# Projection stage: normalised rows split into two bf16 halves and transposed by DMA instead of by the matrix engine, with matching changes to the weight-magnitude sums, output ring and buffers

A Trainium2 kernel in raw Bass for eight cores, reviewed for correctness before it was run.

## The reference

~~~python
import numpy as np
import jax
import jax.numpy as jnp
def _softmax(x, axis=-1):
    return jax.nn.softmax(x, axis=axis)
def _gelu(x):
    return jax.nn.gelu(x, approximate=True)
def _silu(x):
    return jax.nn.silu(x)
def _sigmoid(x):
    return jax.nn.sigmoid(x)
def _layernorm(x, axis=-1, eps=1e-5):
    m = jnp.mean(x, axis=axis, keepdims=True)
    v = jnp.var(x, axis=axis, keepdims=True)
    return (x - m) / jnp.sqrt(v + eps)
def _scatter_add(tgt, idx, src, axis=0):
    return tgt.at[idx].add(src)
def _segment_sum(src, seg, n):
    return jax.ops.segment_sum(src, seg, n)
kernel_name = 'mk_seq_preln_d1_jaxref_2048_0dc755'
def setup_inputs(seed: int = 0):
    np.random.seed(seed)
    _w = jnp.asarray
    def _L0_attn_setup():
        import jax, jax.numpy as jnp
        import numpy as np
        B, T, DM = (2, 4096, 2048)
        H, HKV, HD, CHUNK = (16, 4, 128, 128)
        N_REP = H // HKV
        def _chunked_attention(q, k, v):
            b, h, tq, d = q.shape
            tk = k.shape[2]
            n_chunks = tk // CHUNK
            scale = 1.0 / np.sqrt(d).astype(np.float32)
            k_chunks = k.reshape(b, h, n_chunks, CHUNK, d).transpose(2, 0, 1, 3, 4)
            v_chunks = v.reshape(b, h, n_chunks, CHUNK, d).transpose(2, 0, 1, 3, 4)
            starts = (jnp.arange(n_chunks) * CHUNK).astype(jnp.int32)
            q_pos = jnp.arange(tq)[:, None]
            def step(carry, xs):
                m, s, o = carry
                kc, vc, st = xs
                scores = scale * jnp.einsum('bhqd,bhkd->bhqk', q, kc)
                k_pos = st + jnp.arange(CHUNK)[None, :]
                mask = k_pos > q_pos
                scores = jnp.where(mask[None, None], -jnp.inf, scores)
                chunk_max = scores.max(axis=-1)
                new_max = jnp.maximum(m, chunk_max)
                exp_new = jnp.exp(scores - new_max[..., None])
                chunk_sum = exp_new.sum(axis=-1)
                scale_prev = jnp.exp(m - new_max)
                new_sum = scale_prev * s + chunk_sum
                new_out = scale_prev[..., None] * o + jnp.einsum('bhqk,bhkd->bhqd', exp_new, vc)
                return ((new_max, new_sum, new_out), None)
            init = (jnp.full((b, h, tq), -jnp.inf, jnp.float32), jnp.zeros((b, h, tq), jnp.float32), jnp.zeros((b, h, tq, d), jnp.float32))
            (m, s, o), _ = jax.lax.scan(step, init, (k_chunks, v_chunks, starts))
            return o / s[..., None]
        key = jax.random.key(seed)
        ks = jax.random.split(key, 5)
        s = 0.02
        return {'x': jax.random.normal(ks[0], (B, T, DM), jnp.float32), 'wq': jax.random.normal(ks[1], (DM, H * HD), jnp.float32) * s, 'wk': jax.random.normal(ks[2], (DM, HKV * HD), jnp.float32) * s, 'wv': jax.random.normal(ks[3], (DM, HKV * HD), jnp.float32) * s, 'wo': jax.random.normal(ks[4], (H * HD, DM), jnp.float32) * s}
    _L0_attn_in = _L0_attn_setup()
    def _L0_ffn_setup():
        import jax, jax.numpy as jnp
        import numpy as np
        EPS = 1e-05
        def _quant_weight(w):
            scale = jnp.mean(jnp.abs(w)) + EPS
            wq = jnp.clip(jnp.round(w / scale), -1.0, 1.0)
            return (wq, scale)
        def _quant_act(x):
            s = jnp.max(jnp.abs(x), axis=-1, keepdims=True) / 127.0 + EPS
            xq = jnp.clip(jnp.round(x / s), -128.0, 127.0)
            return (xq, s)
        def _qlinear(x, w):
            wq, ws = _quant_weight(w)
            xq, xs = _quant_act(x)
            y = jnp.einsum('bsi,oi->bso', xq, wq)
            return y * xs * ws
        key = jax.random.key(seed)
        k1, k2, k3, k4 = jax.random.split(key, 4)
        H, I = (2048, 8192)
        x = jax.random.normal(k1, (4, 4096, H), dtype=jnp.float32)
        w_gate = jax.random.normal(k2, (I, H), dtype=jnp.float32) * (1.0 / np.sqrt(H))
        w_up = jax.random.normal(k3, (I, H), dtype=jnp.float32) * (1.0 / np.sqrt(H))
        w_down = jax.random.normal(k4, (H, I), dtype=jnp.float32) * (1.0 / np.sqrt(I))
        return {'x': x, 'w_gate': w_gate, 'w_up': w_up, 'w_down': w_down}
    _L0_ffn_in = _L0_ffn_setup()
    _d = {
        "L0_attn_x": _L0_attn_in["x"],
        "L0_attn_wq": _L0_attn_in["wq"],
        "L0_attn_wk": _L0_attn_in["wk"],
        "L0_attn_wv": _L0_attn_in["wv"],
        "L0_attn_wo": _L0_attn_in["wo"],
        "L0_ffn_w_gate": _L0_ffn_in["w_gate"],
        "L0_ffn_w_up": _L0_ffn_in["w_up"],
        "L0_ffn_w_down": _L0_ffn_in["w_down"],
    }
    _x0 = _d["L0_attn_x"]
    _d["L0_attn_x"] = jax.random.normal(jax.random.fold_in(jax.random.key(seed), 1), (2, 4096, 2048), dtype=_x0.dtype)
    del _x0
    return _d
def reference(L0_attn_x, L0_attn_wq, L0_attn_wk, L0_attn_wv, L0_attn_wo, L0_ffn_w_gate, L0_ffn_w_up, L0_ffn_w_down):
    def _L0_attn_ref(x, wq, wk, wv, wo):
        import jax, jax.numpy as jnp
        import numpy as np
        B, T, DM = (2, 4096, 2048)
        H, HKV, HD, CHUNK = (16, 4, 128, 128)
        N_REP = H // HKV
        def _chunked_attention(q, k, v):
            b, h, tq, d = q.shape
            tk = k.shape[2]
            n_chunks = tk // CHUNK
            scale = 1.0 / np.sqrt(d).astype(np.float32)
            k_chunks = k.reshape(b, h, n_chunks, CHUNK, d).transpose(2, 0, 1, 3, 4)
            v_chunks = v.reshape(b, h, n_chunks, CHUNK, d).transpose(2, 0, 1, 3, 4)
            starts = (jnp.arange(n_chunks) * CHUNK).astype(jnp.int32)
            q_pos = jnp.arange(tq)[:, None]
            def step(carry, xs):
                m, s, o = carry
                kc, vc, st = xs
                scores = scale * jnp.einsum('bhqd,bhkd->bhqk', q, kc)
                k_pos = st + jnp.arange(CHUNK)[None, :]
                mask = k_pos > q_pos
                scores = jnp.where(mask[None, None], -jnp.inf, scores)
                chunk_max = scores.max(axis=-1)
                new_max = jnp.maximum(m, chunk_max)
                exp_new = jnp.exp(scores - new_max[..., None])
                chunk_sum = exp_new.sum(axis=-1)
                scale_prev = jnp.exp(m - new_max)
                new_sum = scale_prev * s + chunk_sum
                new_out = scale_prev[..., None] * o + jnp.einsum('bhqk,bhkd->bhqd', exp_new, vc)
                return ((new_max, new_sum, new_out), None)
            init = (jnp.full((b, h, tq), -jnp.inf, jnp.float32), jnp.zeros((b, h, tq), jnp.float32), jnp.zeros((b, h, tq, d), jnp.float32))
            (m, s, o), _ = jax.lax.scan(step, init, (k_chunks, v_chunks, starts))
            return o / s[..., None]
        b, t, _ = x.shape
        q = (x @ wq).reshape(b, t, H, HD)
        k = (x @ wk).reshape(b, t, HKV, HD)
        v = (x @ wv).reshape(b, t, HKV, HD)
        k = jnp.repeat(k, N_REP, axis=2)
        v = jnp.repeat(v, N_REP, axis=2)
        q = q.transpose(0, 2, 1, 3)
        k = k.transpose(0, 2, 1, 3)
        v = v.transpose(0, 2, 1, 3)
        out = _chunked_attention(q, k, v)
        out = out.transpose(0, 2, 1, 3).reshape(b, t, H * HD)
        return out @ wo
    def _L0_ffn_ref(x, w_gate, w_up, w_down):
        import jax, jax.numpy as jnp
        import numpy as np
        EPS = 1e-05
        def _quant_weight(w):
            scale = jnp.mean(jnp.abs(w)) + EPS
            wq = jnp.clip(jnp.round(w / scale), -1.0, 1.0)
            return (wq, scale)
        def _quant_act(x):
            s = jnp.max(jnp.abs(x), axis=-1, keepdims=True) / 127.0 + EPS
            xq = jnp.clip(jnp.round(x / s), -128.0, 127.0)
            return (xq, s)
        def _qlinear(x, w):
            wq, ws = _quant_weight(w)
            xq, xs = _quant_act(x)
            y = jnp.einsum('bsi,oi->bso', xq, wq)
            return y * xs * ws
        gate = jax.nn.silu(_qlinear(x, w_gate))
        up = _qlinear(x, w_up)
        return _qlinear(gate * up, w_down)
    x = L0_attn_x
    x = x + _L0_attn_ref(_layernorm(x, axis=-1), L0_attn_wq, L0_attn_wk, L0_attn_wv, L0_attn_wo)
    x = x + _L0_ffn_ref(_layernorm(x, axis=-1), L0_ffn_w_gate, L0_ffn_w_up, L0_ffn_w_down)
    return x
~~~

## The kernel before

This version passed the check below.

Parts that the change does not touch are left out, as marked.

~~~python
import numpy as np
from contextlib import ExitStack
import concourse.bass as bass
import concourse.mybir as mybir
from concourse.bass_utils import run_bass_kernel_spmd
from concourse.alu_op_type import AluOpType as OP
F32 = mybir.dt.float32
BF16 = mybir.dt.bfloat16
I32 = mybir.dt.int32
AF = mybir.ActivationFunctionType
AX = mybir.AxisListType.X
B, T, DM = 2, 4096, 2048
H, KVH, HD = 16, 4, 128
NREP = H // KVH
CH = 512
NCH = T // CH
KCH = DM // 128
SCALE = float(1.0 / np.sqrt(np.float32(HD)))
NEG = -1.0e30
EPS = 1e-5
FI = 8192
NTOK = 1024
NT = NTOK // 128
def build_nc():
    nc = bass.Bass("TRN2", target_bir_lowering=False)
    ctx = ExitStack()
    TE, VE, SE, SY, GP = nc.tensor, nc.vector, nc.scalar, nc.sync, nc.gpsimd
    def dram(name, shape, dt, kind):
        return nc.dram_tensor(name, shape, dt, kind=kind).ap()
    d_xq = dram("xq_rows", [NTOK, DM], F32, "ExternalInput")
    d_xkv = dram("x_kv", [T, DM], F32, "ExternalInput")
    d_wq = dram("wq", [DM, DM], F32, "ExternalInput")
    d_wk = dram("wk", [DM, KVH * HD], F32, "ExternalInput")
    d_wv = dram("wv", [DM, KVH * HD], F32, "ExternalInput")
    d_wo = dram("wo", [DM, DM], F32, "ExternalInput")
    d_wgT = dram("wgT", [DM, FI], F32, "ExternalInput")
    d_wuT = dram("wuT", [DM, FI], F32, "ExternalInput")
    d_wdT = dram("wdT", [FI, DM], F32, "ExternalInput")
    d_mask = dram("mask", [128, CH], BF16, "ExternalInput")
    d_ident = dram("ident", [128, 128], BF16, "ExternalInput")
    d_identf = dram("identf", [128, 128], F32, "ExternalInput")
    d_out = dram("out", [NTOK, DM], F32, "ExternalOutput")
    d_h = dram("h_spill", [FI // 128, 128, NTOK], F32, "Internal")
    d_rsp = dram("res_spill", [NTOK, DM], F32, "Internal")
    d_q = [dram(f"q_spill{x}", [H, 128, NTOK], BF16, "Internal") for x in "hl"]
    d_k = [dram(f"k_spill{x}", [KVH, 128, T], BF16, "Internal") for x in "hl"]
    d_v = [dram(f"v_spill{x}", [T, KVH * HD], BF16, "Internal") for x in "hl"]
    d_o = [dram(f"o_spill{x}", [NT, KVH, 128, NREP * 128], BF16, "Internal") for x in "hl"]
    def sem(name):
        return ctx.enter_context(nc.semaphore(name))
    def sb(stack, name, shape, dt):
        return stack.enter_context(nc.sbuf_tensor(name, shape, dt))
    def ps(stack, name, shape, dt):
        return stack.enter_context(nc.psum_tensor(name, shape, dt))
    pbar = sem("pbar")
    bars = [0]
    def barrier():
        bars[0] += 5
        TE.drain().then_inc(pbar, 1)
        VE.drain().then_inc(pbar, 1)
        SE.drain().then_inc(pbar, 1)
        GP.drain().then_inc(pbar, 1)
        SY.drain().then_inc(pbar, 1)
        TE.wait_ge(pbar, bars[0])
        VE.wait_ge(pbar, bars[0])
        SE.wait_ge(pbar, bars[0])
        GP.wait_ge(pbar, bars[0])
        SY.wait_ge(pbar, bars[0])
    ident_s = sb(ctx, "ident_s", [128, 128], BF16)
    identf_s = sb(ctx, "identf_s", [128, 128], F32)
    eps_s = sb(ctx, "eps_s", [128, 1], F32)
    wacc = sb(ctx, "wacc", [128, 192], F32)
    wsml = sb(ctx, "wsml", [128, 16], F32)
    fin = sb(ctx, "fin", [128, 16], F32)
    s_cst, s_eps = sem("cst"), sem("eps")
    abs_src = []
    for d in (d_wgT, d_wuT, d_wdT):
        for r in range(d.shape[0] // 128):
            for c in range(d.shape[1] // 2048):
                abs_src.append(d[r * 128:(r + 1) * 128, c * 2048:(c + 1) * 2048])
    abs_in = [sem("abs_in0"), sem("abs_in1")]
    abs_done = sem("abs_done")
    def abs_load(a, buf):
        SE.dma_start(out=buf[:, (a % 2) * 2048:(a % 2 + 1) * 2048],
                     in_=abs_src[a]).then_inc(abs_in[a % 2], 16)
    def abs_sum(a, buf):
        sl = buf[:, (a % 2) * 2048:(a % 2 + 1) * 2048]
        SE.wait_ge(abs_in[a % 2], 16 * (a // 2 + 1))
        SE.activation(sl, sl, AF.Abs, accum_out=wacc[:, a:a + 1]).then_inc(abs_done, 1)
    ABS_P = 96
    NCI = 10
    groups = [(ci, gi) for ci in range(NCI) for gi in range(16 if ci < 2 else 8)]
    NG = len(groups)
    first_group = [groups.index((ci, 0)) for ci in range(NCI)] + [NG]
    quads_in = [[] for _ in range(NG)]
    tiles_in = [[] for _ in range(NG)]
    for ci in range(1, NCI):
        n = first_group[ci] - first_group[ci - 1]
        for x in range(16):
            s = first_group[ci - 1] + x * (n - 1) // 16
            quads_in[s].append(16 * ci + x)
            if x % 4 == 0:
                tiles_in[s].append(4 * ci + x // 4)
    def stage_p():
        st = ExitStack()
        x_sb = sb(st, "x_sb", [128, 2 * DM], F32)
        lnt = [[sb(st, f"lnt{x}{i}", [128, KCH * CH], BF16) for i in range(2)] for x in "hl"]
        wk = [sb(st, f"wk{x}", [128, KCH * 512], BF16) for x in "hl"]
        wv = [sb(st, f"wv{x}", [128, KCH * 512], BF16) for x in "hl"]
        wf = sb(st, "wf", [128, 2 * 2048], F32)
        wq = [sb(st, f"wq{x}", [128, 2 * 2048], BF16) for x in "hl"]
        og = [sb(st, f"og{x}", [128, 3 * 512], BF16) for x in "hl"]
        ab = sb(st, "ab", [128, 2 * 2048], F32)
        bn6 = sb(st, "bn6", [128, 2 * 24], F32)
        bn2 = sb(st, "bn2", [128, 2 * 2], F32)
        std = sb(st, "std", [128, 2], F32)
        rst = sb(st, "rst", [128, 2], F32)
        tb = [ps(st, f"tb{i}", [128, 512], F32) for i in range(4)]
        pb = [ps(st, f"pb{i}", [128, 512], F32) for i in range(4)]
        x_in = [sem("x_in0"), sem("x_in1")]
        x_free, ln_var, ln_std, ln_y = sem("x_free"), sem("ln_var"), sem("ln_std"), sem("ln_y")
        t_done, t_hi, t_lo = sem("t_done"), sem("t_hi"), sem("t_lo")
        w_in = [sem("w_in0"), sem("w_in1")]
        w_hi, w_lo = sem("w_hi"), sem("w_lo")
        g_done, p_hi, p_lo = sem("g_done"), sem("p_hi"), sem("p_lo")
        o_st = [sem(f"o_st{i}") for i in range(3)]
        items = []
        item_of_q = {}
        for gq in range(32):
            item_of_q[gq] = len(items)
            items.append(("q", gq))
            if 8 <= gq < 16:
                items.append(("kv", gq - 8))
        kv_items_done = max(i for i, x in enumerate(items) if x[0] == "kv") + 1
        def items_for(gq):
            if gq >= 32:
                return []
            i = item_of_q[gq]
            return [i, i + 1] if 8 <= gq < 16 else [i]
        def item_dst(i, x):
            kind, n = items[i]
            if kind == "q":
                return wq[x][:, (n % 2) * 2048:(n % 2 + 1) * 2048]
            w = (wk, wv)[n // 4][x]
            return w[:, (n % 4) * 2048:(n % 4 + 1) * 2048]
        def tile_rows(j):
            return d_xq[j * 128:(j + 1) * 128, :] if j < 8 else d_xkv[(j - 8) * 128:(j - 7) * 128, :]
        def sync():
            def load_x(j):
                if j >= 2:
                    SY.wait_ge(x_free, j - 1)
                SY.dma_start(out=x_sb[:, (j % 2) * DM:(j % 2 + 1) * DM],
                             in_=tile_rows(j)).then_inc(x_in[j % 2], 16)
            def load_w(i):
                kind, n = items[i]
                if i >= 2:
                    SY.wait_ge(w_lo, i - 1)
                dst = wf[:, (i % 2) * 2048:(i % 2 + 1) * 2048]
                if kind == "q":
                    h = n % 16
                    SY.dma_start(out=dst.rearrange("p (k c) -> p k c", k=16),
                                 in_=d_wq[:, h * 128:(h + 1) * 128].rearrange(
                                     "(k p) c -> p k c", p=128)).then_inc(w_in[i % 2], 16)
                else:
                    src = (d_wk, d_wv)[n // 4]
                    SY.dma_start(out=dst.rearrange("p (k c) -> p k c", k=4),
                                 in_=src[(n % 4) * 512:(n % 4 + 1) * 512, :].rearrange(
                                     "(k p) c -> p k c", p=128)).then_inc(w_in[i % 2], 16)
            def store(g):
                ci, gi = groups[g]
                SY.wait_ge(p_lo, g + 1)
                for x in range(2):
                    if ci < 2:
                        dst = d_q[x][gi, :, ci * 512:(ci + 1) * 512]
                    elif gi < 4:
                        dst = d_k[x][gi, :, (ci - 2) * 512:(ci - 1) * 512]
                    else:
                        r0 = (ci - 2) * 512 + (gi - 4) * 128
                        dst = d_v[x][r0:r0 + 128, :]
                    SY.dma_start(out=dst, in_=og[x][:, (g % 3) * 512:(g % 3 + 1) * 512]
                                 ).then_inc(o_st[g % 3], 16)
            load_x(0)
            load_x(1)
            SY.dma_start(out=identf_s[:, :], in_=d_identf).then_inc(s_cst, 16)
            SY.dma_start(out=ident_s[:, :], in_=d_ident).then_inc(s_cst, 16)
            load_w(0)
            load_x(2)
            load_x(3)
            for g in range(NG):
                if g == 0:
                    for j in tiles_in[0]:
                        load_x(j)
                    for i in items_for(1):
                        load_w(i)
                else:
                    store(g - 1)
                if g + 1 < NG:
                    for j in tiles_in[g + 1]:
                        load_x(j)
                for i in items_for(g + 2):
                    load_w(i)
            store(NG - 1)
            for i in range(3):
                SY.wait_ge(o_st[i], 32 * ((NG - i + 2) // 3))
        def tensor():
            def turn(q):
                j, qd = divmod(q, 4)
                TE.wait_ge(ln_y, j + 1)
                if q >= 4:
                    TE.wait_ge(t_lo, q - 3)
                for k in range(4):
                    c = (j % 2) * DM + (qd * 4 + k) * 128
                    t = TE.transpose(tb[q % 4][:, k * 128:(k + 1) * 128], x_sb[:, c:c + 128],
                                     identf_s[:, :])
                t.then_inc(t_done, 1)
                if qd == 3:
                    TE.wait_ge(t_done, q + 1)
                    TE.nop().then_inc(x_free, 1)
            TE.wait_ge(s_cst, 32)
            for q in range(16):
                turn(q)
            for g, (ci, gi) in enumerate(groups):
                if gi == 0:
                    TE.wait_ge(t_lo, 16 * (ci + 1))
                if ci < 2:
                    TE.wait_ge(w_lo, item_of_q[g] + 1)
                elif g == 32:
                    TE.wait_ge(w_lo, kv_items_done)
                if g >= 4:
                    TE.wait_ge(p_lo, g - 3)
                xh, xl = lnt[0][ci % 2], lnt[1][ci % 2]
                out = pb[g % 4][:, :]
                for k in range(KCH):
                    a, z = (k == 0), (k == KCH - 1)
                    ks = slice(k * 512, (k + 1) * 512)
                    if gi < 4 or ci < 2:
                        if ci < 2:
                            c = (g % 2) * 2048 + k * 128
                            wh, wl = wq[0][:, c:c + 128], wq[1][:, c:c + 128]
                        else:
                            c = k * 512 + gi * 128
                            wh, wl = wk[0][:, c:c + 128], wk[1][:, c:c + 128]
                        TE.matmul(out, wh, xh[:, ks], start=a, stop=False)
                        TE.matmul(out, wh, xl[:, ks], start=False, stop=False)
                        t = TE.matmul(out, wl, xh[:, ks], start=False, stop=z)
                    else:
                        c = k * 512 + (gi - 4) * 128
                        TE.matmul(out, xh[:, c:c + 128], wv[0][:, ks], start=a, stop=False)
                        TE.matmul(out, xh[:, c:c + 128], wv[1][:, ks], start=False, stop=False)
                        t = TE.matmul(out, xl[:, c:c + 128], wv[0][:, ks], start=False, stop=z)
                t.then_inc(g_done, 1)
                for q in quads_in[g]:
                    turn(q)
        def quad_dst(q, x):
            j, qd = divmod(q, 4)
            ci, t = divmod(j, 4)
            v = lnt[x][ci % 2][:, qd * 2048:(qd + 1) * 2048]
            return v.rearrange("p (k c) -> p k c", k=4)[:, :, t * 128:(t + 1) * 128]
        def quad_src(q):
            return tb[q % 4][:, :].rearrange("p (k c) -> p k c", k=4)
        def scalar():
            def root(j):
                c = j % 2
                SE.wait_ge(ln_var, j + 1)
                SE.activation(std[:, c:c + 1], bn2[:, 2 * c + 1:2 * c + 2], AF.Sqrt,
                              bias=eps_s[:, 0:1], scale=1.0).then_inc(ln_std, 1)
            def quad_hi(q):
                ci = q // 16
                SE.wait_ge(t_done, q + 1)
                if q % 16 == 0 and ci >= 2:
                    SE.wait_ge(g_done, first_group[ci - 1])
                SE.copy(quad_dst(q, 0), quad_src(q)).then_inc(t_hi, 1)
            def weight_hi(i):
                kind, n = items[i]
                SE.wait_ge(w_in[i % 2], 16 * (i // 2 + 1))
                if kind == "q" and n >= 2:
                    SE.wait_ge(g_done, n - 1)
                SE.copy(item_dst(i, 0), wf[:, (i % 2) * 2048:(i % 2 + 1) * 2048]).then_inc(w_hi, 1)
            SE.wait_ge(s_eps, 1)
            abs_load(0, ab)
            for j in range(4):
                root(j)
                if j == 0:
                    weight_hi(0)
                for qd in range(4):
                    quad_hi(4 * j + qd)
            for g in range(NG):
                for i in items_for(g + 1):
                    weight_hi(i)
                for j in tiles_in[g]:
                    root(j)
                if g < ABS_P:
                    if g >= 1:
                        SE.wait_ge(abs_done, g)
                    abs_load(g + 1, ab) if g + 1 < ABS_P else None
                    abs_sum(g, ab)
                SE.wait_ge(g_done, g + 1)
                if g >= 3:
                    SE.wait_ge(o_st[g % 3], 32 * (g // 3))
                SE.copy(og[0][:, (g % 3) * 512:(g % 3 + 1) * 512],
                        pb[g % 4][:, :]).then_inc(p_hi, 1)
                for q in quads_in[g]:
                    quad_hi(q)
        def vector():
            def norm(j):
                c = j % 2
                x = x_sb[:, c * DM:(c + 1) * DM]
                VE.wait_ge(x_in[c], 16 * (j // 2 + 1))
                for k in range(4):
                    VE.bn_stats(bn6[:, 24 * c + 6 * k:24 * c + 6 * (k + 1)],
                                x_sb[:, c * DM + 512 * k:c * DM + 512 * (k + 1)])
                VE.drain()
                VE.bn_aggr(bn2[:, 2 * c:2 * c + 2], bn6[:, 24 * c:24 * (c + 1)]).then_inc(ln_var, 1)
                VE.wait_ge(ln_std, j + 1)
                VE.reciprocal(rst[:, c:c + 1], std[:, c:c + 1])
                VE.drain()
                VE.tensor_scalar(x, x, bn2[:, 2 * c:2 * c + 1], rst[:, c:c + 1],
                                 op0=OP.subtract, op1=OP.mult).then_inc(ln_y, 1)
            def quad_lo(q):
                VE.wait_ge(t_hi, q + 1)
                VE.tensor_tensor(quad_dst(q, 1), quad_src(q), quad_dst(q, 0),
                                 op=OP.subtract).then_inc(t_lo, 1)
            def weight_lo(i):
                VE.wait_ge(w_hi, i + 1)
                VE.tensor_tensor(item_dst(i, 1), wf[:, (i % 2) * 2048:(i % 2 + 1) * 2048],
                                 item_dst(i, 0), op=OP.subtract).then_inc(w_lo, 1)
            VE.memset(eps_s[:, :], EPS).then_inc(s_eps, 1)
            norm(0)
            for j in range(4):
                if j < 3:
                    norm(j + 1)
                if j == 0:
                    weight_lo(0)
                for qd in range(4):
                    quad_lo(4 * j + qd)
            for g in range(NG):
                for i in items_for(g + 1):
                    weight_lo(i)
                for j in tiles_in[g]:
                    norm(j)
                VE.wait_ge(p_hi, g + 1)
                c = slice((g % 3) * 512, (g % 3 + 1) * 512)
                VE.tensor_tensor(og[1][:, c], pb[g % 4][:, :], og[0][:, c],
                                 op=OP.subtract).then_inc(p_lo, 1)
                for q in quads_in[g]:
                    quad_lo(q)
        sync()
        tensor()
        vector()
        scalar()
        barrier()
        st.close()
    tile_order = (7, 0, 6, 1, 5, 2, 4, 3)
    units = [(g, i) for g in range(KVH) for i in tile_order]
    steps = [(u, g, i, c) for u, (g, i) in enumerate(units) for c in range(i + 1)]
    NS = len(steps)
    first_step, last_step = {}, {}
    for s, (u, g, i, c) in enumerate(steps):
        first_step.setdefault(u, s)
        last_step[u] = s
    GSTEPS = NS // KVH
    LE, LT = 8, 10
    RING = 11
    def stage_a():
        st = ExitStack()
        s_ring = sb(st, "s_ring", [128, RING * 2048], F32)
        kb = [[sb(st, f"kb{x}{i}", [128, T], BF16) for i in range(2)] for x in "hl"]
        vb = [[sb(st, f"vb{x}{i}", [128, T], BF16) for i in range(2)] for x in "hl"]
        mask_s = sb(st, "mask_s", [128, CH], BF16)
        qb = [sb(st, f"qb{x}", [128, 3 * 512], BF16) for x in "hl"]
        pt = [sb(st, f"pt{x}", [128, 4 * 512], BF16) for x in "hl"]
        of = sb(st, "of", [128, 512], F32)
        rb = sb(st, "rb", [128, 512], F32)
        ob = [sb(st, f"ob{x}", [128, 2 * 512], BF16) for x in "hl"]
        ab = sb(st, "ab2", [128, 2 * 2048], F32)
        cm = sb(st, "cm", [128, 16 * 4], F32)
        nb = sb(st, "nb", [128, 2 * 4], F32)
        dn = sb(st, "dn", [128, 2 * 32], F32)
        ds = sb(st, "ds", [128, 4], F32)
        rd = sb(st, "rd", [128, 2 * 4], F32)
        sp = [ps(st, f"sp{i}", [128, 512], F32) for i in range(3)]
        tp = [ps(st, f"tp{i}", [128, 512], F32) for i in range(2)]
        op = [ps(st, f"op{i}", [128, 512], F32) for i in range(2)]
        rp = ps(st, "rp", [128, 512], F32)
        kv_in = [sem("kv_in0"), sem("kv_in1")]
        q_in = [sem(f"q_in{i}") for i in range(3)]
# ... lines 387 to 391 left out
        END = NS + LT + 3
        def ring(s, r):
            o = (s % RING) * 2048 + r * 512
            return s_ring[:, o:o + 512]
        def sync():
            def load_kv(g):
# ... lines 398 to 420 left out
            load_q(0)
            SY.dma_start(out=mask_s[:, :], in_=d_mask).then_inc(s_cst, 16)
            load_kv(0)
            load_q(1)
            load_kv(1)
            load_q(2)
            for n in range(END + 1):
                for u in range(len(units)):
                    if u >= 3 and n == last_step[u - 3] + 1:
                        load_q(u)
                    if n == last_step[u] + LT + 3:
# ... lines 432 to 437 left out
        def tensor():
            def scores(s, r):
# ... lines 440 to 455 left out
                TE.matmul(out, qb[1][:, qc], kh, start=False, stop=True).then_inc(s_done, 1)
            def turn(s, r):
                e = 4 * s + r
                if r == 0:
# ... lines 460 to 467 left out
            def values(e):
# ... lines 469 to 484 left out
                if last:
# ... lines 486 to 492 left out
                    t.then_inc(s_r, 1)
            TE.wait_ge(s_cst, 48)
            for n in range(END):
                for r in range(4):
                    if n < NS:
                        scores(n, r)
                    if 0 <= n - LT < NS:
                        turn(n - LT, r)
                    e = 4 * (n - LT) + r - 2
                    if 0 <= e < 4 * NS:
                        values(e)
        def vector():
            def take(s, r):
# ... lines 506 to 509 left out
                VE.wait_ge(s_done, e + 1)
                if s >= RING and r == 0:
                    VE.wait_ge(a_t, 4 * (s - RING + 1))
                if c > 0:
                    VE.wait_ge(s_cp, e - 3)
                prev = (cm[:, ((s - 1) % 16) * 4 + r:((s - 1) % 16) * 4 + r + 1] if c > 0 else NEG)
                VE.tensor_scalar(ring(s, r), sp[e % 3][:, :], 1.0, prev, op0=OP.mult,
                                 op1=OP.max, accum_out=acc).then_inc(s_cp, 1)
            def p_low(e):
                c = slice((e % 4) * 512, (e % 4 + 1) * 512)
                VE.wait_ge(a_hi, e + 1)
                VE.tensor_tensor(pt[1][:, c], tp[e % 2][:, :], pt[0][:, c],
                                 op=OP.subtract).then_inc(a_lo, 1)
            def denom(u):
                n = units[u][1] + 1
                VE.wait_ge(s_x, 4 * (last_step[u] + 1))
                o = (u % 2) * 32
                VE.reduce_sum(ds[:, :], dn[:, o:o + 4 * n].rearrange("p (c h) -> p h c", h=4),
                              axis=AX)
                VE.drain()
                if u >= 2:
# ... lines 531 to 538 left out
            for n in range(END):
                for u in range(len(units)):
                    if n == last_step[u] + LE + 1:
                        denom(u)
                for r in range(4):
                    if n < NS:
                        take(n, r)
                    if 0 <= n - LT < NS:
                        p_low(4 * (n - LT) + r)
                for u in range(len(units)):
                    if n == last_step[u] + LT + 1:
                        scale_o(u)
        def scalar():
# ... lines 552 to 558 left out
            def p_high(e):
                SE.wait_ge(a_t, e + 1)
                if e >= 4:
                    SE.wait_ge(a_v, e - 3)
                SE.copy(pt[0][:, (e % 4) * 512:(e % 4 + 1) * 512],
                        tp[e % 2][:, :]).then_inc(a_hi, 1)
            def r_copy(u):
                SE.wait_ge(s_r, u + 1)
                if u >= 1:
                    SE.wait_ge(s_of, u)
                SE.copy(rb[:, :], rp[:, :]).then_inc(s_rb, 1)
            def o_high(u):
                SE.wait_ge(s_of, u + 1)
                if u >= 2:
                    SE.wait_ge(st_o[u % 2], 32 * (u // 2))
                SE.copy(ob[0][:, (u % 2) * 512:(u % 2 + 1) * 512], of[:, :]).then_inc(s_oh, 1)
            a = ABS_P
            abs_load(a, ab)
            for n in range(END):
                for r in range(4):
                    if 0 <= n - LE < NS:
                        expo(n - LE, r)
                    if 0 <= n - LT < NS:
                        p_high(4 * (n - LT) + r)
                    for u in range(len(units)):
                        if r == 2 and n == last_step[u] + LT + 1:
                            r_copy(u)
                        if r == 0 and n == last_step[u] + LT + 2:
                            o_high(u)
                if n % 3 != 2 and a < 192:
                    SE.wait_ge(abs_done, a)
                    if a + 1 < 192:
                        abs_load(a + 1, ab)
                    abs_sum(a, ab)
                    a += 1
            assert a == 192
        def gpsimd():
            for n in range(END):
                for u in range(len(units)):
                    if n == last_step[u]:
                        s = last_step[u]
                        GP.wait_ge(s_cp, 4 * (s + 1))
                        if u >= 2:
                            GP.wait_ge(s_x, 4 * (last_step[u - 2] + 1))
                        GP.tensor_scalar(nb[:, (u % 2) * 4:(u % 2 + 1) * 4],
                                         cm[:, (s % 16) * 4:(s % 16 + 1) * 4], -SCALE, None,
                                         op0=OP.mult).then_inc(s_nb, 1)
                    if n == last_step[u] + LT + 2:
                        GP.wait_ge(s_oh, u + 1)
                        c = slice((u % 2) * 512, (u % 2 + 1) * 512)
                        GP.tensor_tensor(ob[1][:, c], of[:, :], ob[0][:, c],
                                         op=OP.subtract).then_inc(s_ol, 1)
        sync()
        tensor()
        vector()
        scalar()
        gpsimd()
        barrier()
        st.close()
    def stage_w():
        st = ExitStack()
        asum = sb(st, "asum", [128, 4], F32)
        onef = sb(st, "onef", [128, 128], F32)
        scp = ps(st, "scp", [128, 4], F32)
        s_cols, s_tot = sem("scale_cols"), sem("scale_tot")
        VE.memset(onef[:, :], 1.0)
        VE.wait_ge(abs_done, 192)
        VE.memset(asum[:, :], 0.0)
        VE.drain()
        for wi in range(3):
            VE.reduce_sum(asum[:, wi:wi + 1], wacc[:, wi * 64:(wi + 1) * 64], axis=AX)
        VE.drain().then_inc(s_cols, 1)
        TE.wait_ge(s_cols, 1)
        TE.matmul(scp[:, :], onef[:, :], asum[:, :], start=True, stop=True).then_inc(s_tot, 1)
        VE.wait_ge(s_tot, 1)
        VE.tensor_scalar(wsml[:, 0:3], scp[:, 0:3], float(2.0 ** -24), EPS, op0=OP.mult, op1=OP.add)
        VE.drain()
        VE.tensor_scalar(wsml[:, 4:7], wsml[:, 0:3], 0.5, None, op0=OP.mult)
        barrier()
        st.close()
    passes = [(half, ob) for half in range(2) for ob in range(4)]
    units_f = [(oc, half, it) for oc in range(FI // 512) for half in range(2) for it in range(4)]
    NU = len(units_f)
    MAGIC = 12582912.0
    staged = []
    for n in range(32):
        staged.append(("o", n))
        if n >= 16:
            staged.append(("f", n - 16))
    staged += [("f", f) for f in range(16, 128)]
    at_o = {n: m for m, (kind, n) in enumerate(staged) if kind == "o"}
    at_f = {n: m for m, (kind, n) in enumerate(staged) if kind == "f"}
    slot_of = [m % 3 if m < 48 else (3, 4, 0, 1, 2)[(m - 48) % 5] for m in range(len(staged))]
    fills, before_in_slot = [], []
    for m, s in enumerate(slot_of):
        fills.append(slot_of[:m + 1].count(s))
        before_in_slot.append(max([x for x in range(m) if slot_of[x] == s], default=None))
    def stage_f():
        st = ExitStack()
        wf01 = sb(st, "wf01", [128, 3 * 2048], F32)
        sg3 = sb(st, "sg3", [128, 2 * 2048], BF16)
        xqt0 = sb(st, "xqt0", [128, KCH * 512], BF16)
        xqr = sb(st, "xqr", [128, 2 * 2048], BF16)
        xsg = sb(st, "xsg", [128, NTOK], F32)
        bn6 = sb(st, "f_bn6", [128, 8 * 24], F32)
        sm = sb(st, "f_sm", [128, 160], F32)
        era_o = ExitStack()
        x1 = [sb(era_o, f"x1_{i}", [128, 4 * DM], F32) for i in range(2)]
        osb = [[sb(era_o, f"osb{x}{i}", [128, 4 * 2048], BF16) for x in "hl"] for i in range(2)]
        wo = [sb(era_o, f"wo{x}", [128, 2 * 2048], BF16) for x in "hl"]
        era_o.close()
        era_f = ExitStack()
        wq1 = [sb(era_f, f"w{x}q1", [128, KCH * 512], BF16) for x in "gu"]
        h_abs = sb(era_f, "h_abs", [128, 2 * 512], F32)
        idle = sb(era_f, "idle_f", [128, 4 * DM - 1024], F32)
        wq0 = [sb(era_f, f"w{x}q0", [128, KCH * 512], BF16) for x in "gu"]
        xqt1 = sb(era_f, "xqt1", [128, KCH * 512], BF16)
        wf34 = sb(era_f, "wf34", [128, 2 * 2048], F32)
        tg = sb(era_f, "tg", [128, 3 * 512], F32)
        hb = sb(era_f, "hb", [128, 3 * 512], F32)
        hmx = sb(era_f, "hmx", [128, NTOK], F32)
        wq_t, xqt = [wq0, wq1], [xqt0, xqt1]
        bank = [ps(st, f"fb{i}", [128, 512], F32) for i in range(6)]
        tctx = ExitStack()
        tr = [ps(tctx, f"ftr{i}", [128, 1024], BF16) for i in range(2)]
        tctx.close()
        trf = [ps(st, f"ftf{i}", [128, 512], F32) for i in range(2)]
        ot_in = [sem("ot_in0"), sem("ot_in1")]
        r_in = [sem("r_in0"), sem("r_in1")]
# ... lines 688 to 702 left out
        def slot_ap(m):
            s = slot_of[m]
            t, c = (wf01, s) if s < 3 else (wf34, s - 3)
            return t[:, c * 2048:(c + 1) * 2048]
        def g_bank(u):
            return bank[(2, 4, 0)[u % 3]][:, :]
        def u_bank(u):
            return bank[(3, 5, 1)[u % 3]][:, :]
        def x1_block(i, ob):
            c = (i % 4) * DM + ob * 512
            return x1[i // 4][:, c:c + 512]
        def sync():
            def load(m):
# ... lines 716 to 729 left out
            def load_o(i):
                for x in range(2):
                    SY.dma_start(out=osb[i // 4][x][:, (i % 4) * 2048:(i % 4 + 1) * 2048].rearrange(
                                     "p (g c) -> p g c", g=KVH),
                                 in_=d_o[x][i].rearrange("g p c -> p g c")
                                 ).then_inc(ot_in[i // 4], 16)
            def load_x(i):
                SY.dma_start(out=x1[i // 4][:, (i % 4) * DM:(i % 4 + 1) * DM],
                             in_=d_xq[i * 128:(i + 1) * 128, :]).then_inc(r_in[i // 4], 16)
# ... lines 739 to 779 left out
        def tensor():
            def project(n):
# ... lines 782 to 786 left out
                for t in range(4):
# ... lines 788 to 800 left out
                    mm.then_inc(o_mm, 1)
            def turn(i):
                TE.wait_ge(s_row, i + 1)
                for a in range(2):
# ... lines 805 to 821 left out
            def gate_up(u):
# ... lines 823 to 828 left out
                for wi, out in ((0, g_bank(u)), (1, u_bank(u))):
                    if half == 0 and it == 0:
                        TE.wait_ge(it_done, at_f[8 * oc + 4 * wi + 3] + 1)
                    if u >= 3:
                        TE.wait_ge((s_tg, s_h)[wi], u - 2)
                    w = wq_t[oc % 2][wi]
                    for k in range(KCH):
                        t = TE.matmul(out, w[:, k * 512 + it * 128:k * 512 + (it + 1) * 128],
                                      xt[:, k * 512:(k + 1) * 512], start=(k == 0),
                                      stop=(k == KCH - 1))
                    t.then_inc((s_g, s_u)[wi], 1)
            for n in range(32):
                project(n)
# ... lines 842 to 860 left out
        def scalar():
            def first(m):
# ... lines 863 to 869 left out
                else:
# ... lines 871 to 873 left out
                    SE.activation(sg3[:, (n % 2) * 2048:(n % 2 + 1) * 2048], slot_ap(m), AF.Sign,
                                  bias=wsml[:, 4 + wi:5 + wi], scale=1.0).then_inc(it_act, 1)
            def root(half):
                SE.wait_ge(s_var, half + 1)
# ... lines 878 to 887 left out
            def spread(half):
                SE.wait_ge(s_xt, half + 1)
                SE.copy(xsg[:, half * 512:(half + 1) * 512], trf[0][:, :]).then_inc(s_xb, 1)
            def silu(u):
                SE.wait_ge(s_tg, u + 1)
# ... lines 893 to 922 left out
        def vector():
            def second(m):
                kind, n = staged[m]
                VE.wait_ge(it_act, m + 1)
                if kind == "o":
                    c = slice((n % 2) * 2048, (n % 2 + 1) * 2048)
                    VE.tensor_tensor(wo[1][:, c], slot_ap(m), wo[0][:, c],
                                     op=OP.subtract).then_inc(it_done, 1)
                else:
                    oc, wi, kq = n // 8, n // 4 % 2, n % 4
# ... lines 933 to 991 left out
            def quantise(i):
# ... lines 993 to 1000 left out
                VE.tensor_scalar(xqr[:, (i % 2) * 2048:(i % 2 + 1) * 2048], x, MAGIC, MAGIC,
                                 op0=OP.add, op1=OP.subtract).then_inc(s_row, 1)
            def gate(u):
                half = units_f[u][1]
# ... lines 1005 to 1079 left out
    def stage_d():
# ... lines 1081 to 1096 left out
        NI = 64
# ... lines 1098 to 1100 left out
        def sync():
# ... lines 1102 to 1109 left out
            def load_res(e):
# ... lines 1111 to 1113 left out
                SY.dma_start(out=ro[:, (e % 4) * 512:(e % 4 + 1) * 512],
                             in_=d_rsp[rows, cols]).then_inc(r_in[e % 4], 16)
            def store(e):
                rows, cols = rows_cols(e)
# ... lines 1118 to 1159 left out
        def scalar():
# ... lines 1161 to 1168 left out
            for a in range(2):
                SE.copy(rrb[:, a * 512:(a + 1) * 512], bank[a][:, :]).then_inc(s_rb, 1)
            for n in range(NI):
                SE.wait_ge(w_in[n % 3], 16 * (n // 3 + 1))
# ... lines 1173 to 1180 left out
        def vector():
# ... lines 1182 to 1189 left out
            def quantise(ic):
# ... lines 1191 to 1197 left out
                VE.tensor_scalar(hq[:, ic * NTOK:(ic + 1) * NTOK], h, MAGIC, MAGIC, op0=OP.add,
                                 op1=OP.subtract).then_inc(s_hq, 1)
            def finish(e):
                r = ro[:, (e % 4) * 512:(e % 4 + 1) * 512]
# ... lines 1202 to 1274 left out
~~~

## The change

The change takes the layer-norm transposes off TensorE and PSUM in the projection stage. ScalarE and VectorE split each normalised 128-token tile into bf16 high and low halves in `yb`, and the sync queue transposes both halves straight into `lnt`. To pay for `yb` in SBUF, the output ring `og` drops from three slots to two. The absolute-sum buffer is halved by cutting the first 96 weight blocks into two 1024-column pieces, giving 288 partial sums, two of them per projection group.

~~~diff
--- before.py
+++ after.py
@@ -68,63 +68,68 @@
         SY.wait_ge(pbar, bars[0])
     ident_s = sb(ctx, "ident_s", [128, 128], BF16)
     identf_s = sb(ctx, "identf_s", [128, 128], F32)
     eps_s = sb(ctx, "eps_s", [128, 1], F32)
-    wacc = sb(ctx, "wacc", [128, 192], F32)
+    wacc = sb(ctx, "wacc", [128, 288], F32)
     wsml = sb(ctx, "wsml", [128, 16], F32)
     fin = sb(ctx, "fin", [128, 16], F32)
     s_cst, s_eps = sem("cst"), sem("eps")
     abs_src = []
     for d in (d_wgT, d_wuT, d_wdT):
         for r in range(d.shape[0] // 128):
             for c in range(d.shape[1] // 2048):
-                abs_src.append(d[r * 128:(r + 1) * 128, c * 2048:(c + 1) * 2048])
+                rows = slice(r * 128, (r + 1) * 128)
+                if len(abs_src) < 192:
+                    abs_src.append(d[rows, c * 2048:c * 2048 + 1024])
+                    abs_src.append(d[rows, c * 2048 + 1024:(c + 1) * 2048])
+                else:
+                    abs_src.append(d[rows, c * 2048:(c + 1) * 2048])
+    ABS_N = len(abs_src)
     abs_in = [sem("abs_in0"), sem("abs_in1")]
     abs_done = sem("abs_done")
+    def abs_tile(a, buf):
+        w = 1024 if a < 192 else 2048
+        return buf[:, (a % 2) * w:(a % 2 + 1) * w]
     def abs_load(a, buf):
-        SE.dma_start(out=buf[:, (a % 2) * 2048:(a % 2 + 1) * 2048],
-                     in_=abs_src[a]).then_inc(abs_in[a % 2], 16)
+        SE.dma_start(out=abs_tile(a, buf), in_=abs_src[a]).then_inc(abs_in[a % 2], 16)
     def abs_sum(a, buf):
-        sl = buf[:, (a % 2) * 2048:(a % 2 + 1) * 2048]
+        sl = abs_tile(a, buf)
         SE.wait_ge(abs_in[a % 2], 16 * (a // 2 + 1))
         SE.activation(sl, sl, AF.Abs, accum_out=wacc[:, a:a + 1]).then_inc(abs_done, 1)
-    ABS_P = 96
+    ABS_P = 192
     NCI = 10
     groups = [(ci, gi) for ci in range(NCI) for gi in range(16 if ci < 2 else 8)]
     NG = len(groups)
     first_group = [groups.index((ci, 0)) for ci in range(NCI)] + [NG]
-    quads_in = [[] for _ in range(NG)]
     tiles_in = [[] for _ in range(NG)]
     for ci in range(1, NCI):
         n = first_group[ci] - first_group[ci - 1]
-        for x in range(16):
-            s = first_group[ci - 1] + x * (n - 1) // 16
-            quads_in[s].append(16 * ci + x)
-            if x % 4 == 0:
-                tiles_in[s].append(4 * ci + x // 4)
+        for t in range(4):
+            tiles_in[first_group[ci - 1] + t * (n - 1) // 4].append(4 * ci + t)
     def stage_p():
         st = ExitStack()
         x_sb = sb(st, "x_sb", [128, 2 * DM], F32)
         lnt = [[sb(st, f"lnt{x}{i}", [128, KCH * CH], BF16) for i in range(2)] for x in "hl"]
         wk = [sb(st, f"wk{x}", [128, KCH * 512], BF16) for x in "hl"]
         wv = [sb(st, f"wv{x}", [128, KCH * 512], BF16) for x in "hl"]
         wf = sb(st, "wf", [128, 2 * 2048], F32)
         wq = [sb(st, f"wq{x}", [128, 2 * 2048], BF16) for x in "hl"]
-        og = [sb(st, f"og{x}", [128, 3 * 512], BF16) for x in "hl"]
-        ab = sb(st, "ab", [128, 2 * 2048], F32)
+        og = [sb(st, f"og{x}", [128, 2 * 512], BF16) for x in "hl"]
+        ab = sb(st, "ab", [128, 2 * 1024], F32)
+        yb = [sb(st, f"yb{x}", [128, 2 * DM], BF16) for x in "hl"]
         bn6 = sb(st, "bn6", [128, 2 * 24], F32)
         bn2 = sb(st, "bn2", [128, 2 * 2], F32)
         std = sb(st, "std", [128, 2], F32)
         rst = sb(st, "rst", [128, 2], F32)
-        tb = [ps(st, f"tb{i}", [128, 512], F32) for i in range(4)]
         pb = [ps(st, f"pb{i}", [128, 512], F32) for i in range(4)]
         x_in = [sem("x_in0"), sem("x_in1")]
-        x_free, ln_var, ln_std, ln_y = sem("x_free"), sem("ln_var"), sem("ln_std"), sem("ln_y")
-        t_done, t_hi, t_lo = sem("t_done"), sem("t_hi"), sem("t_lo")
+        ln_var, ln_std, ln_y = sem("ln_var"), sem("ln_std"), sem("ln_y")
+        y_hi, y_lo = sem("y_hi"), sem("y_lo")
+        y_turned = [sem("y_turned0"), sem("y_turned1")]
         w_in = [sem("w_in0"), sem("w_in1")]
         w_hi, w_lo = sem("w_hi"), sem("w_lo")
         g_done, p_hi, p_lo = sem("g_done"), sem("p_hi"), sem("p_lo")
-        o_st = [sem(f"o_st{i}") for i in range(3)]
+        o_st = [sem(f"o_st{i}") for i in range(2)]
         items = []
         item_of_q = {}
         for gq in range(32):
             item_of_q[gq] = len(items)
@@ -147,9 +152,9 @@
             return d_xq[j * 128:(j + 1) * 128, :] if j < 8 else d_xkv[(j - 8) * 128:(j - 7) * 128, :]
         def sync():
             def load_x(j):
                 if j >= 2:
-                    SY.wait_ge(x_free, j - 1)
+                    SY.wait_ge(y_lo, j - 1)
                 SY.dma_start(out=x_sb[:, (j % 2) * DM:(j % 2 + 1) * DM],
                              in_=tile_rows(j)).then_inc(x_in[j % 2], 16)
             def load_w(i):
                 kind, n = items[i]
@@ -176,53 +181,53 @@
                         dst = d_k[x][gi, :, (ci - 2) * 512:(ci - 1) * 512]
                     else:
                         r0 = (ci - 2) * 512 + (gi - 4) * 128
                         dst = d_v[x][r0:r0 + 128, :]
-                    SY.dma_start(out=dst, in_=og[x][:, (g % 3) * 512:(g % 3 + 1) * 512]
-                                 ).then_inc(o_st[g % 3], 16)
+                    SY.dma_start(out=dst, in_=og[x][:, (g % 2) * 512:(g % 2 + 1) * 512]
+                                 ).then_inc(o_st[g % 2], 16)
+            def turn(j):
+                ci, t = divmod(j, 4)
+                SY.wait_ge(y_lo, j + 1)
+                if t == 0 and ci >= 2:
+                    SY.wait_ge(g_done, first_group[ci - 1])
+                for x in range(2):
+                    dst = lnt[x][ci % 2][:, :].rearrange("p (k c) -> p k c", k=KCH)
+                    SY.dma_start_transpose(out=dst[:, :, t * 128:(t + 1) * 128],
+                                           in_=yb[x][:, (j % 2) * DM:(j % 2 + 1) * DM]
+                                           ).then_inc(y_turned[j % 2], 16)
             load_x(0)
             load_x(1)
             SY.dma_start(out=identf_s[:, :], in_=d_identf).then_inc(s_cst, 16)
             SY.dma_start(out=ident_s[:, :], in_=d_ident).then_inc(s_cst, 16)
             load_w(0)
             load_x(2)
+            turn(0)
             load_x(3)
+            turn(1)
+            for j in tiles_in[0]:
+                load_x(j)
+            turn(2)
+            for i in items_for(1):
+                load_w(i)
+            turn(3)
             for g in range(NG):
-                if g == 0:
-                    for j in tiles_in[0]:
-                        load_x(j)
-                    for i in items_for(1):
-                        load_w(i)
-                else:
+                if g >= 1:
                     store(g - 1)
+                    for j in tiles_in[g - 1]:
+                        turn(j)
                 if g + 1 < NG:
                     for j in tiles_in[g + 1]:
                         load_x(j)
                 for i in items_for(g + 2):
                     load_w(i)
             store(NG - 1)
-            for i in range(3):
-                SY.wait_ge(o_st[i], 32 * ((NG - i + 2) // 3))
+            for i in range(2):
+                SY.wait_ge(o_st[i], 32 * (NG // 2))
         def tensor():
-            def turn(q):
-                j, qd = divmod(q, 4)
-                TE.wait_ge(ln_y, j + 1)
-                if q >= 4:
-                    TE.wait_ge(t_lo, q - 3)
-                for k in range(4):
-                    c = (j % 2) * DM + (qd * 4 + k) * 128
-                    t = TE.transpose(tb[q % 4][:, k * 128:(k + 1) * 128], x_sb[:, c:c + 128],
-                                     identf_s[:, :])
-                t.then_inc(t_done, 1)
-                if qd == 3:
-                    TE.wait_ge(t_done, q + 1)
-                    TE.nop().then_inc(x_free, 1)
-            TE.wait_ge(s_cst, 32)
-            for q in range(16):
-                turn(q)
             for g, (ci, gi) in enumerate(groups):
                 if gi == 0:
-                    TE.wait_ge(t_lo, 16 * (ci + 1))
+                    TE.wait_ge(y_turned[0], 64 * (ci + 1))
+                    TE.wait_ge(y_turned[1], 64 * (ci + 1))
                 if ci < 2:
                     TE.wait_ge(w_lo, item_of_q[g] + 1)
                 elif g == 32:
                     TE.wait_ge(w_lo, kv_items_done)
@@ -248,60 +253,53 @@
                         TE.matmul(out, xh[:, c:c + 128], wv[0][:, ks], start=a, stop=False)
                         TE.matmul(out, xh[:, c:c + 128], wv[1][:, ks], start=False, stop=False)
                         t = TE.matmul(out, xl[:, c:c + 128], wv[0][:, ks], start=False, stop=z)
                 t.then_inc(g_done, 1)
-                for q in quads_in[g]:
-                    turn(q)
-        def quad_dst(q, x):
-            j, qd = divmod(q, 4)
-            ci, t = divmod(j, 4)
-            v = lnt[x][ci % 2][:, qd * 2048:(qd + 1) * 2048]
-            return v.rearrange("p (k c) -> p k c", k=4)[:, :, t * 128:(t + 1) * 128]
-        def quad_src(q):
-            return tb[q % 4][:, :].rearrange("p (k c) -> p k c", k=4)
         def scalar():
             def root(j):
                 c = j % 2
                 SE.wait_ge(ln_var, j + 1)
                 SE.activation(std[:, c:c + 1], bn2[:, 2 * c + 1:2 * c + 2], AF.Sqrt,
                               bias=eps_s[:, 0:1], scale=1.0).then_inc(ln_std, 1)
-            def quad_hi(q):
-                ci = q // 16
-                SE.wait_ge(t_done, q + 1)
-                if q % 16 == 0 and ci >= 2:
-                    SE.wait_ge(g_done, first_group[ci - 1])
-                SE.copy(quad_dst(q, 0), quad_src(q)).then_inc(t_hi, 1)
+            def row_hi(j):
+                c = slice((j % 2) * DM, (j % 2 + 1) * DM)
+                SE.wait_ge(ln_y, j + 1)
+                if j >= 2:
+                    SE.wait_ge(y_turned[j % 2], 32 * (j // 2))
+                SE.copy(yb[0][:, c], x_sb[:, c]).then_inc(y_hi, 1)
             def weight_hi(i):
                 kind, n = items[i]
                 SE.wait_ge(w_in[i % 2], 16 * (i // 2 + 1))
                 if kind == "q" and n >= 2:
                     SE.wait_ge(g_done, n - 1)
                 SE.copy(item_dst(i, 0), wf[:, (i % 2) * 2048:(i % 2 + 1) * 2048]).then_inc(w_hi, 1)
             SE.wait_ge(s_eps, 1)
             abs_load(0, ab)
+            def abs_next(a):
+                if a < ABS_P:
+                    if a >= 1:
+                        SE.wait_ge(abs_done, a)
+                    if a + 1 < ABS_P:
+                        abs_load(a + 1, ab)
+                    abs_sum(a, ab)
             for j in range(4):
                 root(j)
                 if j == 0:
                     weight_hi(0)
-                for qd in range(4):
-                    quad_hi(4 * j + qd)
+                row_hi(j)
             for g in range(NG):
                 for i in items_for(g + 1):
                     weight_hi(i)
                 for j in tiles_in[g]:
                     root(j)
-                if g < ABS_P:
-                    if g >= 1:
-                        SE.wait_ge(abs_done, g)
-                    abs_load(g + 1, ab) if g + 1 < ABS_P else None
-                    abs_sum(g, ab)
+                    row_hi(j)
+                abs_next(2 * g)
                 SE.wait_ge(g_done, g + 1)
-                if g >= 3:
-                    SE.wait_ge(o_st[g % 3], 32 * (g // 3))
-                SE.copy(og[0][:, (g % 3) * 512:(g % 3 + 1) * 512],
+                if g >= 2:
+                    SE.wait_ge(o_st[g % 2], 32 * (g // 2))
+                SE.copy(og[0][:, (g % 2) * 512:(g % 2 + 1) * 512],
                         pb[g % 4][:, :]).then_inc(p_hi, 1)
-                for q in quads_in[g]:
-                    quad_hi(q)
+                abs_next(2 * g + 1)
         def vector():
             def norm(j):
                 c = j % 2
                 x = x_sb[:, c * DM:(c + 1) * DM]
@@ -315,12 +313,13 @@
                 VE.reciprocal(rst[:, c:c + 1], std[:, c:c + 1])
                 VE.drain()
                 VE.tensor_scalar(x, x, bn2[:, 2 * c:2 * c + 1], rst[:, c:c + 1],
                                  op0=OP.subtract, op1=OP.mult).then_inc(ln_y, 1)
-            def quad_lo(q):
-                VE.wait_ge(t_hi, q + 1)
-                VE.tensor_tensor(quad_dst(q, 1), quad_src(q), quad_dst(q, 0),
-                                 op=OP.subtract).then_inc(t_lo, 1)
+            def row_lo(j):
+                c = slice((j % 2) * DM, (j % 2 + 1) * DM)
+                VE.wait_ge(y_hi, j + 1)
+                VE.tensor_tensor(yb[1][:, c], x_sb[:, c], yb[0][:, c],
+                                 op=OP.subtract).then_inc(y_lo, 1)
             def weight_lo(i):
                 VE.wait_ge(w_hi, i + 1)
                 VE.tensor_tensor(item_dst(i, 1), wf[:, (i % 2) * 2048:(i % 2 + 1) * 2048],
                                  item_dst(i, 0), op=OP.subtract).then_inc(w_lo, 1)
@@ -330,21 +329,20 @@
                 if j < 3:
                     norm(j + 1)
                 if j == 0:
                     weight_lo(0)
-                for qd in range(4):
-                    quad_lo(4 * j + qd)
+                row_lo(j)
             for g in range(NG):
                 for i in items_for(g + 1):
                     weight_lo(i)
                 for j in tiles_in[g]:
                     norm(j)
                 VE.wait_ge(p_hi, g + 1)
-                c = slice((g % 3) * 512, (g % 3 + 1) * 512)
+                c = slice((g % 2) * 512, (g % 2 + 1) * 512)
                 VE.tensor_tensor(og[1][:, c], pb[g % 4][:, :], og[0][:, c],
                                  op=OP.subtract).then_inc(p_lo, 1)
-                for q in quads_in[g]:
-                    quad_lo(q)
+                for j in tiles_in[g]:
+                    row_lo(j)
         sync()
         tensor()
         vector()
         scalar()
@@ -584,15 +582,15 @@
                         if r == 2 and n == last_step[u] + LT + 1:
                             r_copy(u)
                         if r == 0 and n == last_step[u] + LT + 2:
                             o_high(u)
-                if n % 3 != 2 and a < 192:
+                if n % 3 != 2 and a < ABS_N:
                     SE.wait_ge(abs_done, a)
-                    if a + 1 < 192:
+                    if a + 1 < ABS_N:
                         abs_load(a + 1, ab)
                     abs_sum(a, ab)
                     a += 1
-            assert a == 192
+            assert a == ABS_N
         def gpsimd():
             for n in range(END):
                 for u in range(len(units)):
                     if n == last_step[u]:
@@ -621,13 +619,13 @@
         onef = sb(st, "onef", [128, 128], F32)
         scp = ps(st, "scp", [128, 4], F32)
         s_cols, s_tot = sem("scale_cols"), sem("scale_tot")
         VE.memset(onef[:, :], 1.0)
-        VE.wait_ge(abs_done, 192)
+        VE.wait_ge(abs_done, ABS_N)
         VE.memset(asum[:, :], 0.0)
         VE.drain()
         for wi in range(3):
-            VE.reduce_sum(asum[:, wi:wi + 1], wacc[:, wi * 64:(wi + 1) * 64], axis=AX)
+            VE.reduce_sum(asum[:, wi:wi + 1], wacc[:, (0, 128, 224)[wi]:(128, 224, 288)[wi]], axis=AX)
         VE.drain().then_inc(s_cols, 1)
         TE.wait_ge(s_cols, 1)
         TE.matmul(scp[:, :], onef[:, :], asum[:, :], start=True, stop=True).then_inc(s_tot, 1)
         VE.wait_ge(s_tot, 1)
~~~

## The check

The check is the build for the chip, then a run in the instruction-level simulator with its race detector on. The run must end, and the outputs must be finite and agree with the reference within bounds. The ways it can end:

A. it passes
B. a data race: two accesses to the same memory (SBUF, PSUM or DRAM) that nothing orders, a PSUM bank conflict among them
C. a semaphore race: a wait that different increments can meet, or an increment or clear that is not ordered with a wait and can change what the wait sees
D. deadlock or hang: instructions wait on each other for ever, whether the build finds the cycle, the simulator stops, or the run times out
E. NaN or inf turns up in an output or on the way
F. wrong values: finite, but they differ from the reference by more than the check allows
G. a read of memory that was never written or still holds another tile's data, or an access out of bounds
H. the build refuses the kernel: no space, an operand or instruction that the hardware rules do not allow, or a check of the builder such as low-precision accumulation
I. the chip stops the program with an error

## The review, before the run

**Transpose form (least trusted).** `SY.dma_start_transpose` takes a `[128, 2048]` bf16 SBUF source and a `[128, 16, 128]` strided destination. The Trainium skill's DMA page asks for HWDGE issue, an SBUF destination, a 2-byte dtype, partitions in multiples of 16 and 32-byte alignment.
- Issue from SP, dtype and partition count all hold.
- The slice offset `t*128` is 256 bytes. The base depends on the allocator rounding up the 4-byte `eps_s`, which the code does not show.
- The old layout put feature block `kk` at column `kk*512 + t*128`. The new view gives the same, provided the call means `out[p,k,c] = in[c, k*128+p]`.
- Only SP transposes, so there is no second crossbar stream. ScalarE's DMAs are plain loads.

**`y_turned`.** Each tile adds 32 (two DMAs) on its parity.
- `row_hi(j)` waits for `32 * (j // 2)`, exactly all earlier turns of that parity.
- TensorE waits for `64 * (ci + 1)` on both, two tiles per parity per chunk. The final value is 640, covering all 40 tiles.
- Turn j+2 cannot start before turn j lands, because `y_lo` follows `y_hi`, which follows that wait. No wait can be met by a later turn's increments.

**`x_sb`.** `load_x(j)` waits `y_lo >= j-1`. `row_lo(j-2)` waits for `row_hi(j-2)`, so both readers are finished. TensorE no longer reads it.

**`yb`.** `row_hi` waits for the earlier transposes. `row_lo` inherits that through `y_hi`. `turn(j)` waits `y_lo >= j+1`, which covers both halves.

**`lnt`.** The first turn of chunk ci>=2 waits `g_done >= first_group[ci-1]`, the end of chunk ci-2, which used the same buffer. Later turns follow in SP order.

**Startup.**
- SP runs load 2, turn 0, load 3, turn 1, load 4, turn 2, weight 1, turn 3.
- VectorE runs norm 0, norm 1, weight 0, low 0, norm 2, low 1, norm 3, low 2, low 3.
- Load 3 needs low 1, which needs norm 2, which needs load 2 and root 2. Root 2 follows only `row_hi(1)`. `row_hi(2)` needs turn 0, already issued. There is no cycle.

**Steady state.**
- Tiles sit at offsets 0, 3, 7, 11 in 16-group chunks and 0, 1, 3, 5 in 8-group chunks.
- Turns run in the following SP trip, after `store(g-1)`. `row_lo` ends VectorE's group g-1, so SP never waits on a later group.
- The tightest case is tile t=2 at f+3. It needs turn t=0, issued in SP trip f+1.
- The last turn of an 8-group chunk is in trip f+6, before the next chunk's matmuls.
- For doubled weight items, `load_w(9)` in trip 6 needs `weight_lo(7)`, at the start of VectorE group 6 and loaded in trip 5. This is safe.

**`og`, two slots.** Before group g there are `g // 2` stores of its parity, matching `32 * (g // 2)`. The end wait is `32 * 48` for 96 groups. `store(g-2)` runs in SP trip g-1 and does not depend on the copy of group g.

**Absolute sums.**
- 64 gate blocks give 128 entries, 32 up blocks give 64, the other 32 up blocks stay whole, and 64 down blocks follow. The total is 288.
- The bounds 128, 224, 288 match, and 192 = 2 × 96 groups.
- Stage A has 157 trips, 105 of them usable for the remaining 96 sums.
- `abs_load(a+1)` follows `abs_done >= a`, so its buffer is free. The `abs_in` counts carry across the stage boundary.

**Space.**
- Stage P holds 204 KiB of large buffers plus about 2.3 KiB, within roughly 208 KiB.
- Stage F holds 204 KiB plus about 3.4 KiB, leaving about 600 bytes after `wacc` grows by 384. Stage D is not fully shown.

**Constants and stage end.** The dropped `s_cst` wait is covered by stage A's wait for 48. Every transpose is awaited by TensorE before the barrier.

**Numerics.** The same bf16 high/low split is taken before the transpose instead of after it, so values should match. The sum order changes only at rounding level.

Chances: A 68%, B 3%, C 2%, D 3%, E 1%, F 6%, G 2%, H 14%, I 1%.
Forecast: A.

## The result

The version passed the check. It also gave the right result on a Trainium2 chip.

## Why

**Startup order.** `load_x(2)` waits `SY.wait_ge(y_lo, j - 1)`, so it needs `row_lo(0)`. In VectorE's code `weight_lo(0)` stands before `row_lo(0)`, and it needs `weight_hi(0)`, which needs `load_w(0)`. SP issues `load_w(0)` just before `load_x(2)`. With those two swapped, SP would wait for VectorE, and VectorE, through ScalarE, for a load standing later in SP's code.

Tile 4, the only entry of `tiles_in[0]`, is as delicate. Its load needs `row_lo(2)`, which needs `row_hi(2)`, which waits for 32 on `y_turned[0]`, that is for `turn(0)`. SP places `turn(0)` and `turn(1)` before that load. Had all startup turns been put after it, this would be a deadlock (not run).

**`yb` reuse.** `turn(j)` waits `SY.wait_ge(y_lo, j + 1)`. VectorE raises `y_lo` only after waiting for `y_hi`, so both halves are written before either transpose reads them. The next writer of the slot waits `SE.wait_ge(y_turned[j % 2], 32 * (j // 2))`. Each turn adds 32 in two DMAs, and `j // 2` turns of that parity precede tile j. The wait covers both halves, and `row_lo` inherits it through `y_hi`.

The parity split matters. Two consecutive turns can be in flight together, so on one shared semaphore partial increments of the later turn could help meet a wait meant for the earlier one. Here a turn of the same parity two tiles later cannot be issued until the wait has been met.

**`lnt`.** TensorE waits for `64 * (ci + 1)` on both semaphores at each chunk's first group: two tiles per parity, 32 each. The chunk's buffer is refilled after `SY.wait_ge(g_done, first_group[ci - 1])`. That turn also follows `store(g - 1)` with g - 1 equal to `first_group[ci - 1]`, whose `p_lo` wait already implies the old readers have finished. Both therefore order the reuse.

**Steady state.** A tile's turn is issued in the SP trip after its group. In an 8-group chunk tiles sit at offsets 0, 1, 3 and 5. The closest same-parity pair is offsets 0 and 3, and the first one's turn is in the trip for offset 1. SP's waits there need nothing later than VectorE's work of the group at offset 0, so this pair makes no cycle.

**`og`.** The reuse wait `32 * (g // 2)` equals the stores already made on that parity. The final `32 * (NG // 2)` is 32 × 48 for 96 groups. The old divisor of 3 left in one of these two waits would have made it too weak (not run).

**Absolute sums.** Gate gives 128 entries, up gives 64 halves plus 32 whole blocks, and down gives 64. The bounds 128, 224 and 288 match. Equal thirds of 96 would have mixed gate sums into the up scale. Even entries 0 to 190 make 96 loads on `abs_in[0]`, so entry 192 in stage A waits for 97 × 16.

**Values.** The split is the same bf16 high and low pair, taken before the transpose rather than after. The Trainium skill's page "DMA: Bandwidth & Descriptors" limits the transpose to 2-byte data, an SBUF destination and an HWDGE issuer; `yb`, `lnt` and `SY` satisfy these.

**Not settled.** The printed code does not define how `dma_start_transpose` fills a three-dimensional destination, nor the base address of `yb` and `lnt`. The passing check and the right result on the chip show that both are in order here, but not by what margin. Nothing shown gives timing.

## On a chip

The Trainium skill's page "DMA: Bandwidth & Descriptors" says that on the chip crossbar transposes in flight from two descriptor streams can silently corrupt each other, which nothing shown says the simulator models. In stage P of the printed code only `SY` issues transposes, ScalarE's `abs_load` is a plain DMA, and the chip run gave the right result. How often it was run is not shown.

## The review in hindsight

The forecast was right. The deciding steps were the `y_turned` count ("No wait can be met by a later turn's increments"), the startup walk and the 288-entry tally. The doubts about the transpose were stated as conditions ("provided the call means `out[p,k,c] = in[c, k*128+p]`") and the result closed them.

One gap is real but harmless. The startup walk followed load 3 to "There is no cycle", while the tighter chains are `load_w(0)` before `load_x(2)`, and `turn(0)` before the load of tile 4. The review listed `row_hi(2)` needing turn 0 but did not carry it on to that load, which depends on it through `row_lo(2)`. It also left `load_w(0)` out of SP's startup list.

For `lnt`, it named the `g_done` wait as the guard. The preceding `store` wait orders the same reuse.

## What to carry to other kernels

When a transpose moves from the matrix engine to a DMA queue, that queue gains waits on the compute engines, so walk its startup order against each engine's code order, including loads that stand earlier in the same queue. Count full completion increments per buffer slot, and give slots that can be in flight together their own semaphores. Check the DMA transpose's rules on issuer, dtype, destination and single stream. When partial sums are cut unevenly, recount the column bounds of every group that is reduced.
